# Reordering of VectorE and TensorE work inside the software-pipelined attention step: one top-k round, the context transpose and value averaging, and the probability-value matmuls

A Trainium2 kernel in raw Bass, reviewed for correctness before it was run.

## The reference

~~~python
import numpy as np
import jax
import jax.numpy as jnp
def _softmax(x, axis=-1):
    return jax.nn.softmax(x, axis=axis)
def _gelu(x):
    return jax.nn.gelu(x, approximate=True)
def _silu(x):
    return jax.nn.silu(x)
def _sigmoid(x):
    return jax.nn.sigmoid(x)
def _layernorm(x, axis=-1, eps=1e-05):
    m = jnp.mean(x, axis=axis, keepdims=True)
    v = jnp.var(x, axis=axis, keepdims=True)
    return (x - m) / jnp.sqrt(v + eps)
def _scatter_add(tgt, idx, src, axis=0):
    return tgt.at[idx].add(src)
def _segment_sum(src, seg, n):
    return jax.ops.segment_sum(src, seg, n)
kernel_name = 'mk_decoder_preln_d1_seqx_r4_ef3fed'
def setup_inputs(seed: int=0):
    np.random.seed(seed)
    _w = jnp.asarray
    def _rec_inputs():
        import jax
        import jax.numpy as jnp
        _rk = jax.random.key(seed)
        x = 7.22e-05 + 1 * jax.random.normal(jax.random.fold_in(_rk, 1), (64, 128, 256), jnp.float32)
        _lenS = 128 - jax.random.randint(jax.random.fold_in(_rk, 7), (64,), 0, max(1, 128 // 4) + 1, jnp.int32)
        _lenS2 = 128 - jax.random.randint(jax.random.fold_in(_rk, 8), (64,), 0, max(1, 128 // 4) + 1, jnp.int32)
        _ctx_1024P = jax.random.normal(jax.random.fold_in(_rk, 11), (64, 16, 256), jnp.float32)
        _ctx_1024c = jax.random.dirichlet(jax.random.fold_in(_rk, 511), 0.3 * jnp.ones((16,), jnp.float32), (64, 128))
        _ctx_1024t = jnp.einsum('bsk,bkd->bsd', _ctx_1024c, _ctx_1024P)
        _ctx_1024t = _ctx_1024t * jax.lax.rsqrt(jnp.mean(jnp.square(_ctx_1024t)) + 1e-12) * 0.953939
        ctx_1024 = 4.13588e-05 + 0.999923 * (_ctx_1024t + 0.3 * jax.random.normal(jax.random.fold_in(_rk, 611), (64, 128, 256), jnp.float32))
        return (x, ctx_1024)
    x, ctx_1024 = _rec_inputs()
    def _L0_attn_setup():
        import math
        import jax, jax.numpy as jnp
        import numpy as np
        B, L, D, H = (4, 1024, 256, 16)
        D_K = D // H
        FACTOR = 5
        U = min(max(1, int(FACTOR * math.log(L + 1))), L)
        key = jax.random.key(seed)
        ks = jax.random.split(key, 10)
        s = 1.0 / math.sqrt(D)
        return {'x': jax.random.normal(ks[0], (B, L, D), jnp.float32), 'W_q': jax.random.normal(ks[1], (D, D), jnp.float32) * s, 'b_q': jax.random.normal(ks[2], (D,), jnp.float32) * s, 'W_k': jax.random.normal(ks[3], (D, D), jnp.float32) * s, 'b_k': jax.random.normal(ks[4], (D,), jnp.float32) * s, 'W_v': jax.random.normal(ks[5], (D, D), jnp.float32) * s, 'b_v': jax.random.normal(ks[6], (D,), jnp.float32) * s, 'W_o': jax.random.normal(ks[7], (D, D), jnp.float32) * s, 'b_o': jax.random.normal(ks[8], (D,), jnp.float32) * s, 'k_sample_idx': jax.random.randint(ks[9], (U,), 0, L, jnp.int32)}
    _L0_attn_all = _L0_attn_setup()
    _L0_attn_in = {k: v for k, v in _L0_attn_all.items() if k in ('W_q', 'b_q', 'W_k', 'b_k', 'W_v', 'b_v', 'W_o', 'b_o', 'k_sample_idx')}
    del _L0_attn_all
    def _L0_xattn_setup():
        import jax, jax.numpy as jnp
        import numpy as np
        BETA = 256
        NUM_HEADS = 16
        NORM = (BETA // NUM_HEADS) ** (-0.5)
        key = jax.random.key(seed)
        ks = jax.random.split(key, 6)
        B, N = (4, 512)
        D_in_q = D_in_k = D_in_v = 256
        D_out_k = D_out_v = 256
        q = jax.random.normal(ks[0], (B, N, D_in_q), dtype=jnp.float32)
        k = jax.random.normal(ks[1], (B, N, D_in_k), dtype=jnp.float32)
        v = jax.random.normal(ks[2], (B, N, D_in_v), dtype=jnp.float32)
        Wq = jax.random.normal(ks[3], (D_out_k, D_in_q), dtype=jnp.float32) * D_in_q ** (-0.5)
        Wk = jax.random.normal(ks[4], (D_out_k, D_in_k), dtype=jnp.float32) * D_in_k ** (-0.5)
        Wv = jax.random.normal(ks[5], (D_out_v, D_in_v), dtype=jnp.float32) * D_in_v ** (-0.5)
        return {'q': q, 'k': k, 'v': v, 'Wq': Wq, 'Wk': Wk, 'Wv': Wv}
    _L0_xattn_all = _L0_xattn_setup()
    _L0_xattn_in = {k: v for k, v in _L0_xattn_all.items() if k in ('Wq', 'Wk', 'Wv')}
    del _L0_xattn_all
    def _L0_ffn_setup():
        import jax, jax.numpy as jnp
        import numpy as np
        B, S, D, O, E, K = (2, 512, 256, 256, 8, 2)
        key = jax.random.key(seed)
        ks = jax.random.split(key, 6)
        def w(k, shape, fan_in):
            return jax.random.normal(k, shape, jnp.float32) * fan_in ** (-0.5)
        return {'x': jax.random.normal(ks[0], (B, S, D), jnp.float32), 'gate_w': w(ks[1], (E, D), D), 'gate_b': jnp.zeros((E,), jnp.float32), 'w1': w(ks[2], (E, D, O), D), 'b1': jnp.zeros((E, O), jnp.float32), 'w2': w(ks[3], (E, O, O), O), 'b2': jnp.zeros((E, O), jnp.float32), 'w3': w(ks[4], (E, O, O), O), 'b3': jnp.zeros((E, O), jnp.float32)}
    _L0_ffn_all = _L0_ffn_setup()
    _L0_ffn_in = {k: v for k, v in _L0_ffn_all.items() if k in ('gate_w', 'gate_b', 'w1', 'b1', 'w2', 'b2', 'w3', 'b3')}
    del _L0_ffn_all
    return {'x': x, 'ctx_1024': ctx_1024, 'L0_attn_W_q': _L0_attn_in['W_q'], 'L0_attn_b_q': _L0_attn_in['b_q'], 'L0_attn_W_k': _L0_attn_in['W_k'], 'L0_attn_b_k': _L0_attn_in['b_k'], 'L0_attn_W_v': _L0_attn_in['W_v'], 'L0_attn_b_v': _L0_attn_in['b_v'], 'L0_attn_W_o': _L0_attn_in['W_o'], 'L0_attn_b_o': _L0_attn_in['b_o'], 'L0_attn_k_sample_idx': _L0_attn_in['k_sample_idx'], 'L0_xattn_Wq': _L0_xattn_in['Wq'], 'L0_xattn_Wk': _L0_xattn_in['Wk'], 'L0_xattn_Wv': _L0_xattn_in['Wv'], 'L0_ffn_gate_w': _L0_ffn_in['gate_w'], 'L0_ffn_gate_b': _L0_ffn_in['gate_b'], 'L0_ffn_w1': _L0_ffn_in['w1'], 'L0_ffn_b1': _L0_ffn_in['b1'], 'L0_ffn_w2': _L0_ffn_in['w2'], 'L0_ffn_b2': _L0_ffn_in['b2'], 'L0_ffn_w3': _L0_ffn_in['w3'], 'L0_ffn_b3': _L0_ffn_in['b3']}
def reference(x, ctx_1024, L0_attn_W_q, L0_attn_b_q, L0_attn_W_k, L0_attn_b_k, L0_attn_W_v, L0_attn_b_v, L0_attn_W_o, L0_attn_b_o, L0_attn_k_sample_idx, L0_xattn_Wq, L0_xattn_Wk, L0_xattn_Wv, L0_ffn_gate_w, L0_ffn_gate_b, L0_ffn_w1, L0_ffn_b1, L0_ffn_w2, L0_ffn_b2, L0_ffn_w3, L0_ffn_b3):
    import jax
    import jax.numpy as jnp
    def _L0_attn_ref(x, W_q, b_q, W_k, b_k, W_v, b_v, W_o, b_o, k_sample_idx):
        import math
        import jax, jax.numpy as jnp
        import numpy as np
        B, L, D, H = (4, 1024, 256, 16)
        D_K = D // H
        FACTOR = 5
        U = min(max(1, int(FACTOR * math.log(L + 1))), L)
        b, l, d = x.shape
        Q = (x @ W_q + b_q).reshape(b, l, H, D_K).transpose(0, 2, 1, 3)
        K = (x @ W_k + b_k).reshape(b, l, H, D_K).transpose(0, 2, 1, 3)
        V = (x @ W_v + b_v).reshape(b, l, H, D_K).transpose(0, 2, 1, 3)
        K_sample = K[:, :, k_sample_idx, :]
        QKs = jnp.einsum('bhld,bhud->bhlu', Q, K_sample)
        M = QKs.max(axis=-1) - QKs.mean(axis=-1)
        u = k_sample_idx.shape[0]
        _, top_idx = jax.lax.top_k(M, u)
        Q_sparse = jnp.take_along_axis(Q, top_idx[..., None], axis=2)
        scale = math.sqrt(D_K)
        attn = jax.nn.softmax(jnp.einsum('bhud,bhld->bhul', Q_sparse, K) / scale, axis=-1)
        sparse_out = jnp.einsum('bhul,bhld->bhud', attn, V)
        context = jnp.broadcast_to(V.mean(axis=2, keepdims=True), V.shape)
        b_idx = jnp.arange(b)[:, None, None]
        h_idx = jnp.arange(H)[None, :, None]
        context = context.at[b_idx, h_idx, top_idx].set(sparse_out)
        context = context.transpose(0, 2, 1, 3).reshape(b, l, d)
        return context @ W_o + b_o
    def _L0_xattn_ref(q, k, v, Wq, Wk, Wv):
        import jax, jax.numpy as jnp
        import numpy as np
        BETA = 256
        NUM_HEADS = 16
        NORM = (BETA // NUM_HEADS) ** (-0.5)
        qp = jax.nn.relu(jnp.einsum('bnd,od->bno', q, Wq))
        kp = jax.nn.relu(jnp.einsum('bnd,od->bno', k, Wk))
        vp = jax.nn.relu(jnp.einsum('bnd,od->bno', v, Wv))
        B, N, D = qp.shape
        dh = D // NUM_HEADS
        qh = qp.reshape(B, N, NUM_HEADS, dh)
        kh = kp.reshape(B, N, NUM_HEADS, dh)
        vh = vp.reshape(B, N, NUM_HEADS, vp.shape[-1] // NUM_HEADS)
        E = NORM * jnp.einsum('bqhd,bkhd->bhqk', qh, kh)
        A = jax.nn.softmax(E, axis=-1)
        out = jnp.einsum('bhqk,bkhd->bqhd', A, vh)
        return out.reshape(B, N, -1)
    def _L0_ffn_ref(x, gate_w, gate_b, w1, b1, w2, b2, w3, b3):
        import jax, jax.numpy as jnp
        import numpy as np
        B, S, D, O, E, K = (2, 512, 256, 256, 8, 2)
        probs = jax.nn.softmax(x @ gate_w.T + gate_b, axis=-1)
        _, topi = jax.lax.top_k(probs, K)
        onehot = jax.nn.one_hot(topi, E, dtype=probs.dtype)
        cw = jnp.einsum('bske,bsk->bse', onehot, probs[..., :K])
        out = jnp.zeros(x.shape[:2] + (O,), x.dtype)
        for e in range(E):
            h = jax.nn.relu(x @ w1[e] + b1[e])
            h = jax.nn.relu(h @ w2[e] + b2[e])
            h = h @ w3[e] + b3[e]
            out = out + cw[..., e:e + 1] * h
        return out
    x = x + _L0_attn_ref(_layernorm(x, axis=-1), L0_attn_W_q, L0_attn_b_q, L0_attn_W_k, L0_attn_b_k, L0_attn_W_v, L0_attn_b_v, L0_attn_W_o, L0_attn_b_o, L0_attn_k_sample_idx)
    x = x + _L0_xattn_ref(_layernorm(x, axis=-1), ctx_1024, ctx_1024, L0_xattn_Wq, L0_xattn_Wk, L0_xattn_Wv)
    x = x + _L0_ffn_ref(_layernorm(x, axis=-1), L0_ffn_gate_w, L0_ffn_gate_b, L0_ffn_w1, L0_ffn_b1, L0_ffn_w2, L0_ffn_b2, L0_ffn_w3, L0_ffn_b3)
    return x
_drawn_inputs = setup_inputs
def setup_inputs(seed=0):
    import zlib
    import numpy as np
    out = dict(_drawn_inputs(seed))
    spreads = {'L0_ffn_gate_b': (0.0, 0.1),
     'L0_ffn_b1': (0.0, 0.794),
     'L0_ffn_b2': (0.0, 0.561),
     'L0_ffn_b3': (0.0, 0.386)}
    factors = {'L0_attn_b_q': 3.312, 'L0_attn_b_k': 8.0}
    for name, (base, spread) in spreads.items():
        noise = np.random.default_rng([zlib.crc32(name.encode()), seed]).standard_normal(out[name].shape)
        drawn = base * np.exp(spread * noise) if base else spread * noise
        out[name] = jnp.asarray(drawn.astype(out[name].dtype))
    for name, factor in factors.items():
        out[name] = (out[name] * factor).astype(out[name].dtype)
    return out
~~~

## The kernel before

This version passed the check below.

Parts that the change does not touch are left out, as marked.

~~~python
import concourse.bass as bass
from concourse import mybir
from contextlib import ExitStack
B, L, D, H, U, NE = 64, 128, 256, 16, 34, 8
DH = D // H
NC = D // 128
HQ = 4
NQ = H // HQ
UM = U + 1
HS = 32
TS = 3
TR = TS * 128
NT = (B * L * 2 + NE * (TR - 1)) // TR
RC = B * L + TR
SL = -(-B * L // TR)
RW = D + 2
NOWHERE = float(4 * B * L)
WL = NC * D
WP = 3 * WL + 2 * NC
TB = 3
EPS = 1e-5
GONE = -3.0e38
def decoder_block(nc, x, ctx, wq, bq, wk, bk, wv, bv, wo, bo, sidx, xwqT, xwkT, xwvT,
# ... lines 24 to 27 left out
    ALU, ACT, AX = mybir.AluOpType, mybir.ActivationFunctionType, mybir.AxisListType.X
    st = ExitStack()
    with st:
        def sb(name, shape, dt=f32):
            return st.enter_context(nc.sbuf_tensor(name, shape, dt))
        def sem(name):
            return st.enter_context(nc.semaphore(name))
        bank = [st.enter_context(nc.psum_tensor(f"bank{i}", [128, 512], f32)) for i in range(8)]
        ps_s = {"b": bank[0], "d": bank[1]}
        ps_at = bank[2]
        ps_o = {"b": bank[3], "d": bank[4]}
        m0, m1, m2 = bank[5], bank[6], bank[7]
        ident = sb("ident", [128, 128])
        hmask = sb("hmask", [128, HQ])
        iota8 = sb("iota8", [128, NE])
        kcol = sb("kcol", [128, 1])
        mean_w = sb("mean_w", [128, 128])
        epsc = sb("epsc", [128, 1])
        mhalf = sb("mhalf", [128, 1])
# ... lines 47 to 67 left out
        kbd = {"b": sb("kbd", [128, 2, NC, HQ, L]), "d": sb("xkbd", [128, 2, NC, HQ, L])}
        vh = {"b": sb("vh", [128, 2, H, HS]), "d": sb("xvh", [128, 2, H, HS])}
        mean_v = sb("mean_v", [128, 2, D])
        ksbd = sb("ksbd", [128, NC, HQ, UM])
# ... lines 72 to 83 left out
        xrden = sb("xrden", [128, H])
        ctxa, ctxv, umean = sb("ctxa", [128, D]), sb("ctxv", [128, D]), sb("umean", [128, D])
        ctxT = sb("ctxT", [128, NC, L])
        xn2, xn2T = sb("xn2", [128, D]), sb("xn2T", [128, NC, L])
# ... lines 88 to 127 left out
        x3T = [prT[k][:, :, :].rearrange("p j l -> p (j l)")[:, 0:TR] for k in "bd"]
        h1, h2 = (vh[k][:, :, :, :].rearrange("p c h e -> p c (h e)")[:, :, 0:TR] for k in "bd")
        dest = sb("dest", [128, TB, TS], u32)
        rows_d = nc.dram_tensor("dispatched", (NE * RC + TR, RW), f32, kind="Internal").ap()
        S = {}
# ... lines 133 to 137 left out
        STEPS = B + 8
        PRO, LAST = 5, B // 2
        BODIES = (STEPS + 1) // 2
        ANY = 1 << 20
# ... lines 142 to 167 left out
        HALVES = [range(0, (TS + 1) // 2), range((TS + 1) // 2, TS)]
# ... lines 169 to 250 left out
        CONST, LATE = 11, 13
        @block.gpsimd
        def _(pool):
            pool.memset(mean_w[:, :], 1.0 / L)
            pool.memset(epsc[:, :], EPS)
            pool.memset(mhalf[:, :], -0.5)
            for k in "bd":
                pool.memset(vh[k][:, :, :, :], 0.0).then_inc(s("zeroed"), 1)
            pool.wait_ge(s("zeroed"), 2)
            for k in "bd":
                pool.memset(vh[k][:, :, :, DH:DH + 1], 1.0).then_inc(s("ones_set"), 1)
            pool.wait_ge(s("ones_set"), 2)
            pool.memset(ones[:, :], 1.0)
# ... lines 264 to 281 left out
            def step(u, i, par):
# ... lines 283 to 285 left out
                if on(t):
                    ge(pool, "l_xn", t + 1)
                    pool.tensor_tensor(xall[:, bass.ds(t, 1), :].rearrange("p b n -> p (b n)"),
                                       xall[:, bass.ds(t, 1), :].rearrange("p b n -> p (b n)"),
                                       bo_s[:, :], ALU.add).then_inc(s("c_xb"), 1)
                    j = (i - 1) if par else (i - 2)
                    ge(pool, "k_sel", j + 1)
                    ge(pool, "a_mean", t + 1)
                    ge(pool, "c_context", t)
                    pool.tensor_tensor(umean[:, :].rearrange("p (h d) -> p h d", h=H),
                                       mean_v[:, p, :].rearrange("p (h d) -> p h d", h=H),
                                       nsel[:, p, :].unsqueeze(2).to_broadcast([128, H, DH]),
                                       ALU.mult).then_inc(s("c_umean"), 1)
                j = i - 4
# ... lines 300 to 349 left out
        def _(act):
# ... lines 351 to 358 left out
            def exp(k, t, g):
                ge(act, f"{k}_shifted", 4 * t + g + 1, 4 * B)
                act.activation(pr[k][:, g % 2, :, :], pr[k][:, g % 2, :, :], ACT.Exp, scale=DH ** -0.5).then_inc(s(f"{k}_probs"), 1)
            def copy_T(k, t, g):
                ge(act, f"{k}_probsT", 4 * t + g + 1, 4 * B)
# ... lines 364 to 373 left out
            def step(u, i, par):
                if is_int(u) and u == 3:
                    act.wait_ge(s("late_in"), 16 * LATE)
                q = quads(u)
                tA, pA, tC, pC, tG = u - 1, parity(par, 1), u - 3, parity(par, 3), u - 5
                j = i - 1
                topk = par == 1 and on2(j)
                jF = (i - 3) if par else (i - 4)
                for m in range(8):
                    if m == 0 and on(tA):
# ... lines 384 to 386 left out
                    if m == 1 and on(u - 6):
                        ge(act, "f_turned", u - 5)
                        ge(act, "f_gated", (i - 3) if par else (i - 3), B // 2)
                        act.activation(x3p[:, :, par * L:(par + 1) * L], m2[:, 256:512].rearrange("p (c l) -> p c l", c=NC),
                                       ACT.Copy).then_inc(s("f_x3T"), 1)
# ... lines 392 to 402 left out
                    if m == 2 and on(tA):
                        ge(act, "a_projected", tA + 1)
                        ge(act, "b_scores", 4 * tA - 4, 4 * B)
                        for c in range(NC):
                            last = act.activation(qT["b"][:, pA, c, :], m0[:, c * L:(c + 1) * L], ACT.Identity,
                                                  bias=bq_s[:, c:c + 1])
                        last.then_inc(s("b_queries"), 1)
# ... lines 410 to 413 left out
                    if m == 5 and on(tC):
                        ge(act, "c_ctx_turned", tC + 1)
                        ge(act, "c_out", tC)
                        ge(act, "a_averaged", tA + 1)
                        act.activation(ctxT[:, :, :], two(m1), ACT.Copy).then_inc(s("c_ctxT"), 1)
                    if m == 5 and on(tA):
                        ge(act, "a_averaged", tA + 1)
                        ge(act, "c_umean", tA - 1)
                        act.activation(mean_v[:, pA, :], m1[:, 256:512], ACT.Copy).then_inc(s("a_mean"), 1)
                    if m == 6 and par == 1 and on2(jF):
                        ge(act, "f_gated", jF + 1)
                        ge(act, "f_back", jF)
                        act.activation(lgT[:, :], m1[0:NE, 0:2 * L], ACT.Identity, bias=gb_s[:, 0:1]).then_inc(s("f_lgT"), 1)
                    if m == 6 and on(tC):
                        ge(act, "e_projected", tC + 1)
                        ge(act, "d_keys", tC)
                        act.activation(xkT[:, :, :], two(m2), ACT.Relu).then_inc(s("e_kT"), 1)
                        ge(act, "d_pv", 4 * tC - 4, 4 * B)
                        act.activation(vh["d"][:, pC, :, 0:DH], m2[:, 256:512].rearrange("p (h d) -> p h d", h=H),
                                       ACT.Relu).then_inc(s("d_values"), 1)
                    if m == 7 and on(tC):
                        ge(act, "c_xn_turned", tC + 1)
                        ge(act, "c_queried", tC)
                        act.activation(xn2T[:, :, :], two(m1), ACT.Copy).then_inc(s("c_xnT"), 1)
                    if on(q[m - 2][1]):
                        copy_T(*q[m - 2])
                    if on(q[m][1]):
                        exp(*q[m])
                    if m == 7 and on(tC):
                        ge(act, "c_queried", tC + 1)
                        ge(act, "d_scores", 4 * tC - 4, 4 * B)
                        act.activation(qT["d"][:, pC, :, :], two(m1), ACT.Relu).then_inc(s("d_queries"), 1)
                    if m == 7 and par == 0 and on2(j):
                        ge(act, "k_turned", j + 1)
# ... lines 448 to 476 left out
        def _(dve):
# ... lines 478 to 493 left out
            def quad(k, t, g, between):
# ... lines 495 to 500 left out
                dve.tensor_tensor(pr[k][:, g % 2, :, :], S4, mx[k][:, :].unsqueeze(2).to_broadcast([128, HQ, L]),
                                  ALU.subtract).then_inc(s(f"{k}_shifted"), 1)
            def top_max(j, r):
                ge(dve, "k_mT", j + 1)
                ge(dve, "k_taken", j * 5 + r, ANY)
# ... lines 506 to 518 left out
            def sampled_scores(tA, pA, r, pair):
                ge(dve, "a_scored", 2 * tA + r + 1, 2 * B)
                W4 = smax[:, :].rearrange("p (c r j) -> p c r j", c=NC, r=2)
                V4 = mtok[:, pA, :].rearrange("p (c r j) -> p c r j", c=NC, r=2)
                SS = m0[:, 0:NC * HQ * UM].rearrange("p (c j u) -> p c j u", c=NC, j=HQ)
                dve.reduce_max(W4[:, :, r, :], SS[:, :, :, 0:U], AX).then_inc(s("a_smax"), 1)
# ... lines 525 to 530 left out
            def heads(ap):
                return ap.rearrange("p (h d) -> p h d", h=H)
            def step(u, i, par):
                if is_int(u) and u == 3:
                    dve.wait_ge(s("late_in"), 16 * LATE)
                q = quads(u)
                tA, pA, tC, pC, tG = u - 1, parity(par, 1), u - 3, parity(par, 3), u - 5
                j = i - 1
                topk = par == 1 and on2(j)
                jF = i - 4
                gate = par == 0 and on2(jF)
                for m in range(8):
                    def between():
                        if topk and m == 0:
                            top_max(j, 0)
                        if topk and m == 1:
                            top_taken(j, 1)
                        if topk and m == 2:
                            top_taken(j, 3)
                        if topk and m == 3:
                            ge(dve, "k_sel_turned", j + 1)
                            ge(dve, "c_umean", 2 * j)
                            dve.tensor_copy(sel[:, :, :], m2[:, 0:32].rearrange("p (b h) -> p b h", b=2)).then_inc(s("k_sel1"), 1)
                            dve.tensor_scalar(nsel[:, :, :], m2[:, 0:32].rearrange("p (b h) -> p b h", b=2), -1.0, 1.0,
                                              ALU.mult, ALU.add).then_inc(s("k_sel"), 1)
                    if on(q[m][1]):
                        quad(*q[m], between)
                    else:
                        between()
                    if m == 0 and gate:
                        L8 = m1[:, 0:2 * NE].rearrange("p (b e) -> p b e", b=2)
                        ge(dve, "f_back", jF + 1)
                        dve.reduce_max(gm[:, :], L8, AX).then_inc(s("f_gm"), 1)
                        ge(dve, "f_gm", jF + 1)
                        dve.tensor_tensor(lg[:, :, :], L8, gm[:, :].unsqueeze(2).to_broadcast([128, 2, NE]), ALU.subtract)\
                            .then_inc(s("f_shifted"), 1)
                    if m == 2 and gate:
                        ge(dve, "f_exp", jF + 1)
                        dve.reduce_sum(gs[:, :], pe_[:, :, :], AX).then_inc(s("f_gsum"), 1)
                        ge(dve, "f_gsum", jF + 1)
                        dve.reciprocal(gr[:, :], gs[:, :]).then_inc(s("f_grec"), 1)
                        ge(dve, "f_grec", jF + 1)
                        dve.tensor_tensor(probs[:, :, :], pe_[:, :, :], gr[:, :].unsqueeze(2).to_broadcast([128, 2, NE]),
                                          ALU.mult).then_inc(s("f_p"), 1)
                        ge(dve, "f_p", jF + 1)
                        ge(dve, "dispatched", jF * 64, ANY)
                        dve.tensor_copy(xrow[:, :, :, D + 1], probs[:, :, 0:2]).then_inc(s("f_weigh"), 1)
                        alone(dve)
                        for b in range(2):
                            last = dve.max(pt8[:, b, :], probs[:, b, :])
                        last.then_inc(s("f_top"), 1)
                    if m == 0 and topk:
                        top_taken(j, 0)
                        top_max(j, 1)
                    if m == 1 and topk:
                        top_max(j, 2)
                    if m == 1 and on(tA):
                        ge(dve, "a_kv", tA + 1)
                        ge(dve, "a_sampled", tA)
                        dve.tensor_tensor(ktok[:, :], m0[:, 0:D], bk_s[:, :], ALU.add).then_inc(s("a_ktok"), 1)
                        ge(dve, "b_pv", 4 * tA - 4, 4 * B)
                        dve.tensor_tensor(vh["b"][:, pA, :, 0:DH], heads(m0[:, D:2 * D]), heads(bv_s[:, :]), ALU.add)\
                            .then_inc(s("b_values"), 1)
                    if m == 1 and topk:
                        top_taken(j, 2)
                        top_max(j, 3)
                    if m == 2 and topk:
                        top_max(j, 4)
                        ge(dve, "k_max", j * 5 + 5, ANY)
                        dve.tensor_copy(top2[:, 0:U % 8], top8[:, 0:U % 8]).then_inc(s("k_top2"), 1)
                        ge(dve, "k_top2", j + 1)
                        alone(dve)
                        dve.match_replace(mT[1][:, :], top2[:, :], mT[0][:, :], GONE).then_inc(s("k_taken"), 1)
                        ge(dve, "k_taken", j * 5 + 5, ANY)
                        ge(dve, "k_sel_turned", j)
                        dve.tensor_scalar(selT[:, :], mT[1][:, :], GONE, None, ALU.is_equal).then_inc(s("k_selT"), 1)
                    if m == 3 and on(tC):
                        jC = (i - 1) if par else (i - 2)
                        O = m1[:, :].rearrange("p (h e) -> p h e", h=H)
                        ge(dve, "c_oT_turned", tC + 1)
                        dve.reciprocal(rden[:, :], O[:, :, DH]).then_inc(s("c_rden"), 1)
                        ge(dve, "c_rden", tC + 1)
                        ge(dve, "k_sel", jC + 1)
                        dve.tensor_tensor(wsel[:, :], rden[:, :], sel[:, pC, :], ALU.mult).then_inc(s("c_wsel"), 1)
                        ge(dve, "c_wsel", tC + 1)
                        dve.tensor_tensor(heads(ctxa[:, :]), O[:, :, 0:DH],
                                          wsel[:, :].unsqueeze(2).to_broadcast([128, H, DH]), ALU.mult)\
                            .then_inc(s("c_scaled"), 1)
                        ge(dve, "c_scaled", tC + 1)
                        ge(dve, "c_umean", tC + 1)
                        ge(dve, "c_ctx_turned", tC)
                        dve.tensor_tensor(ctxv[:, :], ctxa[:, :], umean[:, :], ALU.add).then_inc(s("c_context"), 1)
                    if m == 3 and gate:
                        ge(dve, "f_top", jF + 1)
                        alone(dve)
                        for b in range(2):
                            last = dve.max_index(pi8[:, b, :], pt8[:, b, :], probs[:, b, :])
                        last.then_inc(s("f_ti"), 1)
                        ge(dve, "f_ti", jF + 1)
                        dve.tensor_copy(pf2[:, :, :], pi8[:, :, 0:2]).then_inc(s("f_tf"), 1)
                        ge(dve, "f_tf", jF + 1)
                        dve.tensor_tensor(oh[:, :, :, :].rearrange("p b k e -> p (b k) e"),
                                          iota8[:, :].unsqueeze(1).to_broadcast([128, 4, NE]),
                                          pf2[:, :, :].rearrange("p b k -> p (b k)").unsqueeze(2).to_broadcast([128, 4, NE]),
                                          ALU.is_equal).then_inc(s("f_oh"), 1)
                        ge(dve, "f_oh", jF + 1)
                        ge(dve, "f_chosen", jF)
                        dve.tensor_tensor(both[:, :, :], oh[:, :, 0, :], oh[:, :, 1, :], ALU.add).then_inc(s("f_both"), 1)
                    if m == 3 and on(tA):
                        ge(dve, "a_sampled", tA + 1)
                        ge(dve, "a_scored", 2 * tA, 2 * B)
                        dve.tensor_tensor(ksbd[:, :, :, :],
                                          m0[:, 256:256 + NC * UM].rearrange("p (c u) -> p c u", c=NC).unsqueeze(2)
                                          .to_broadcast([128, NC, HQ, UM]),
                                          hmask[:, :].unsqueeze(1).unsqueeze(3).to_broadcast([128, NC, HQ, UM]),
                                          ALU.mult).then_inc(s("a_ksbd"), 1)
                    if m == 4 and on(tG):
                        O = m2[:, :].rearrange("p (h e) -> p h e", h=H)
                        ge(dve, "g_oT_turned", tG + 1)
                        dve.reciprocal(xrden[:, :], O[:, :, DH]).then_inc(s("g_rden"), 1)
                        ge(dve, "g_rden", tG + 1)
                        dve.tensor_tensor(heads(xatt[:, :]), O[:, :, 0:DH],
                                          xrden[:, :].unsqueeze(2).to_broadcast([128, H, DH]), ALU.mult)\
                            .then_inc(s("g_scaled"), 1)
                        ge(dve, "g_scaled", tG + 1)
# ... lines 656 to 662 left out
                    if m == 5 and on(tA):
                        sampled_scores(tA, pA, 0, i if par else i - 1)
                    if m == 5 and on(tC):
                        ge(dve, "c_out", tC + 1)
                        ge(dve, "c_xb", tC + 1)
                        dve.tensor_tensor(tile(tC), m1[:, 0:D], tile(tC), ALU.add).then_inc(s("c_x1"), 1)
                    if m == 5 and on(u):
                        ge(dve, f"x_in{par}", i * 16 + 16, 16 * B)
# ... lines 671 to 679 left out
                    if m == 6 and gate:
                        ge(dve, "f_pos", jF + 1)
                        dve.tensor_tensor(posE[:, :, :], m1[:, 0:2 * NE].rearrange("p (b e) -> p b e", b=2),
                                          row0[:, :].unsqueeze(1).to_broadcast([128, 2, NE]), ALU.add).then_inc(s("f_posE"), 1)
                    if m == 6 and on(tC):
# ... lines 685 to 695 left out
                    if m == 6 and on(tA):
                        sampled_scores(tA, pA, 1, i if par else i - 1)
                    if m == 6 and gate:
                        ge(dve, "f_posE", jF + 1)
# ... lines 700 to 730 left out
            dve.wait_ge(s("t_counted"), 1)
            link(dve.tensor_tensor(pad0[:, :], m1[:, 0:NE], row0[:, :], ALU.add))
            link(dve.tensor_copy(cnt[:, :], m1[:, 0:NE]))
            dve.tensor_copy(pad_i[:, :], pad0[:, :]).then_inc(s("t_pads"), 1)
            link(dve.tensor_tensor(cmpS[:, :, :], cnt[:, :].unsqueeze(2).to_broadcast([128, NE, SL]),
# ... lines 736 to 783 left out
        def _(pe):
            mm = nc.tensor.matmul
            def scores(k, t, g, p):
                c, r = g // 2, g % 2
# ... lines 788 to 791 left out
                ge(pe, f"{k}_shifted", 4 * t + g, 4 * B)
                mm(ps_s[k][:, :], qT[k][rows, p, c, :], kbd[k][rows, p, c, :, :].rearrange("p j l -> p (j l)"),
                   start=True, stop=True).then_inc(s(f"{k}_scores"), 1)
            def turn_probs(k, t, g):
                ge(pe, f"{k}_probs", 4 * t + g + 1, 4 * B)
                if k == "b":
                    ge(pe, "d_prT", 4 * (t - 2) + g, 4 * B)
                    if is_int(t):
                        ge(pe, "b_prT", 4 * t + g, 4 * B)
                else:
                    ge(pe, "b_prT", 4 * (t + 2) + g + 1, 4 * B)
                    if is_int(t):
# ... lines 804 to 806 left out
                last.then_inc(s(f"{k}_probsT"), 1)
            def pv(k, t, g, p):
                ge(pe, f"{k}_prT", 4 * t + g + 1, 4 * B)
                if g == 0:
                    ge(pe, f"{k}_values", t + 1)
                    ge(pe, f"{k}_oT", t)
                for j in range(HQ):
                    last = mm(ps_o[k][HS * j:HS * j + HS, g * L:(g + 1) * L], vh[k][:, p, HQ * g + j, :], prT[k][:, j, :],
                              start=True, stop=True, skip_group_check=True)
                last.then_inc(s(f"{k}_pv"), 1)
            def turn(dst, src, n=NC):
                for c in range(n):
                    last = nc.tensor.transpose(dst[:, c * L:(c + 1) * L], src[:, c * 128:(c + 1) * 128], ident[:, :])
                return last
            def rows_out(dst, w, src):
                for c in range(NC):
                    for k in range(NC):
                        last = mm(dst[:, c * L:(c + 1) * L], w[:, k, c * 128:(c + 1) * 128], src[:, k, :],
                                  start=(k == 0), stop=(k == NC - 1))
                return last
# ... lines 827 to 829 left out
            def step(u, i, par):
                if is_int(u) and u == 3:
                    pe.wait_ge(s("late_in"), 16 * LATE)
                q = quads(u)
                tA, pA, tC, pC, tG = u - 1, parity(par, 1), u - 3, parity(par, 3), u - 5
                j = i - 1
                topk = par == 1 and (not is_int(j) or 0 <= j < B // 2)
                for m in range(8):
                    k, t, g = q[m]
                    if on(t):
                        scores(k, t, g, par)
                    if m == 0 and on(tA):
                        ge(pe, "l_xn", tA + 1)
                        ge(pe, "a_m", 2 * tA, 2 * B)
                        turn(m0, xn[:, pA, :]).then_inc(s("a_transposed"), 1)
                    if m == 0 and par == 0 and on2(i - 4):
                        ge(pe, "f_lgT", i - 4 + 1)
                        ge(pe, "d_queries", u - 3)
                        alone(pe)
                        for b in range(2):
                            last = nc.tensor.transpose(m1[:, b * NE:(b + 1) * NE], lgT[:, b * L:(b + 1) * L], ident[0:NE, 0:NE])
                        last.then_inc(s("f_back"), 1)
                    if m == 1 and on(tA):
                        ge(pe, "a_xnT", tA + 1)
                        for k in range(NC):
                            last = mm(m0[:, :], xnT[:, k, :], wkv_s[:, k, :], start=(k == 0), stop=(k == NC - 1))
                        last.then_inc(s("a_kv"), 1)
                    if m == 1 and on(q[-2][1]):
                        pv(*q[-2], 1 - par)
                    if m == 2 and on(tA):
                        ge(pe, "a_ktok", tA + 1)
                        ge(pe, "b_values", tA + 1)
                        rows_out(m0, wq_s, xnT).then_inc(s("a_projected"), 1)
                    if m == 2 and on(tC):
                        ge(pe, "b_oT", tC + 1)
                        ge(pe, "d_queries", tC)
                        if par == 0 and on2(i - 4):
                            ge(pe, "f_shifted", i - 4 + 1)
                        turn(m1, oT["b"][:, :, :].rearrange("p g l -> p (g l)"), NQ).then_inc(s("c_oT_turned"), 1)
                    if m == 3 and topk:
                        ge(pe, "k_selT", j + 1)
                        ge(pe, "e_cT", tC + 1)
                        alone(pe)
                        nc.tensor.transpose(m2[:, 0:32], selT[:, :], ident[0:32, 0:32]).then_inc(s("k_sel_turned"), 1)
                    if m == 3 and on(tA):
                        ge(pe, "b_queries", tA + 1)
                        turn(m0, ktok)
                        for c in range(NC):
                            last = mm(m0[:, 256 + c * UM:256 + (c + 1) * UM], ktok[:, c * 128:(c + 1) * 128], samp[:, :],
                                      start=True, stop=True)
                        last.then_inc(s("a_sampled"), 1)
                    if m == 4 and on(tG):
                        ge(pe, "d_oT", tG + 1)
                        ge(pe, "e_cT", tC + 1)
                        if topk:
                            ge(pe, "k_sel", j + 1)
                        turn(m2, oT["d"][:, :, :].rearrange("p g l -> p (g l)"), NQ).then_inc(s("g_oT_turned"), 1)
                    if m == 4 and on(tC):
                        ge(pe, "c_context", tC + 1)
                        turn(m1, ctxv).then_inc(s("c_ctx_turned"), 1)
                    if m == 4 and on(tA):
                        ge(pe, "a_mean", tA)
                        ge(pe, "b_values", tA + 1)
                        mm(m1[:, 256:512].rearrange("p (h d) -> p h d", h=H), mean_w[:, :], vh["b"][:, pA, :, 0:DH],
                           start=True, stop=True).then_inc(s("a_averaged"), 1)
                    if m == 6 and on(tC):
                        ge(pe, "g_scaled", tG + 1)
                        ge(pe, "e_cT", tC + 1)
                        if topk:
                            ge(pe, "k_sel", j + 1)
                        rows_out(m2, xwk_s, cT)
                        for k in range(NC):
                            last = mm(m2[:, 256:512], cT[:, k, :], xwv_s[:, k, :], start=(k == 0), stop=(k == NC - 1))
                        last.then_inc(s("e_projected"), 1)
                    if m in (5, 6) and on(tA):
                        r = m - 5
                        if r == 0:
                            ge(pe, "a_kT", tA + 1)
                            ge(pe, "a_ksbd", tA + 1)
                        else:
                            ge(pe, "a_m", 2 * tA + 1, 2 * B)
                        rows = slice(64 * r, 64 * r + 64)
                        for c in range(NC):
                            last = mm(m0[:, c * HQ * UM:(c + 1) * HQ * UM], qT["b"][rows, pA, c, :],
                                      ksbd[rows, c, :, :].rearrange("p j u -> p (j u)"), start=True, stop=True)
                        last.then_inc(s("a_scored"), 1)
                    if m == 6 and par == 1 and on2(i - 3):
                        ge(pe, "f_x3T", i * 2 - 4)
                        ge(pe, "c_x1", tC + 1)
                        for k in range(NC):
                            last = mm(m1[0:NE, 0:2 * L], gw_s[:, k, :], x3p[:, k, :], start=(k == 0), stop=(k == NC - 1))
                        last.then_inc(s("f_gated"), 1)
                    if m == 6 and par == 0 and on2(i - 4):
                        ge(pe, "f_both", i - 4 + 1)
                        ge(pe, "f_before", i - 4 + 1)
                        ge(pe, "f_before0", i - 4 + 1)
                        ge(pe, "c_x1", tC + 1)
                        P8 = m1[:, 0:2 * NE]
                        mm(P8, ones[:, :], before[:, :, :].rearrange("p b e -> p (b e)"), start=True, stop=False)
                        mm(P8, tri[:, :], both[:, :, :].rearrange("p b e -> p (b e)"), start=False, stop=True)\
                            .then_inc(s("f_pos"), 1)
                    if m == 7 and on(tC):
                        ge(pe, "c_xn", tC + 1)
                        if par == 1 and on2(i - 3):
                            ge(pe, "f_lgT", i - 3 + 1)
                        if par == 0 and on2(i - 4):
                            ge(pe, "f_posE", i - 4 + 1)
                        turn(m1, xn2).then_inc(s("c_xn_turned"), 1)
                    if on(q[m - 3][1]) and m != 1:
                        pv(*q[m - 3], par if m >= 3 else 1 - par)
                    if on(q[m - 2][1]):
                        turn_probs(*q[m - 2])
                    if m == 0 and on(u - 6):
                        ge(pe, "f_xn", u - 5)
                        ge(pe, "e_kT", tC)
                        ge(pe, "d_values", tC)
                        ge(pe, "g_scaled", tG)
                        if topk:
                            ge(pe, "k_mT", j + 1)
                        turn(m2[:, 256:512], xn3[:, par, :]).then_inc(s("f_turned"), 1)
                    if m == 1 and on(tC):
                        jC = (i - 1) if par else (i - 2)
                        ge(pe, f"ctx_in{pC}", jC * 16 + 16, 16 * B)
                        ge(pe, "e_kT", tC)
                        ge(pe, "d_values", tC)
                        ge(pe, "f_x3T", u - 5)
                        if topk:
                            ge(pe, "k_mT", j + 1)
                        turn(m2, cin[:, pC, :]).then_inc(s("e_transposed"), 1)
                    if m == 5 and on(tC):
                        ge(pe, "c_ctxT", tC + 1)
                        ge(pe, "a_mean", tA + 1)
                        for k in range(NC):
                            last = mm(m1[:, 0:D], ctxT[:, k, :], wo_s[:, k, :], start=(k == 0), stop=(k == NC - 1))
                        last.then_inc(s("c_out"), 1)
                    if m == 7 and on(tC):
                        ge(pe, "c_xnT", tC + 1)
                        rows_out(m1, xwq_s, xn2T).then_inc(s("c_queried"), 1)
                    if m == 7 and par == 0 and on2(j):
                        ge(pe, "a_m", j * 4 + 4, 2 * B)
                        ge(pe, "e_kT", tC + 1)
                        ge(pe, "d_values", tC + 1)
                        ge(pe, "g_scaled", tG + 1)
                        nc.tensor.transpose(m2[0:32, 0:L], mtok[:, :, :].rearrange("p b h -> p (b h)"), ident[:, :])\
                            .then_inc(s("k_turned"), 1)
            run_bodies(pe, step)
            pe.wait_ge(s("f_chosen"), B // 2)
            pe.wait_ge(s("f_posE"), B // 2)
            pe.wait_ge(s("d_queries"), B)
            mm(m1[:, 0:NE], ones[:, :], chosen[:, :], start=True, stop=True).then_inc(s("t_counted"), 1)
            def weights(q, layer):
                return wt[:, q, layer * WL:(layer + 1) * WL].rearrange("p (k n) -> p k n", k=NC)
            def turn_rows(i, q):
                pe.wait_ge(s(f"tile_in{q}"), tiles_in(i, q))
                for c in range(NC):
                    ge(pe, "x_T", i * 2 + c - 1, ANY)
                    for sub in range(TS):
                        last = nc.tensor.transpose(bank[6 + c][:, sub * 128:(sub + 1) * 128],
                                                   xs[:, q, sub, c * 128:(c + 1) * 128], ident[:, :])
                    last.then_inc(s("x_turned"), 1)
            def layer1(i, q):
                ge(pe, "x_T", i * 2 + 2, ANY)
                for c in range(NC):
                    ge(pe, f"h1_{c}", i, ANY)
                    for k in range(NC):
                        last = mm(bank[c][:, 0:TR], weights(q, 0)[:, k, c * 128:(c + 1) * 128], x3T[k],
                                  start=(k == 0), stop=(k == NC - 1))
                    last.then_inc(s("h1_out"), 1)
            def tile(i, q):
                if is_int(i) and i == 0:
                    turn_rows(0, 0)
                    layer1(0, 0)
                more = not is_int(i) or i + 1 < NT
                if more:
                    turn_rows(i + 1, (q + 1) % TB)
                ge(pe, "h1_0", i + 1, ANY)
                ge(pe, "h1_1", i + 1, ANY)
                for c in range(NC):
                    ge(pe, f"h2_{c}", i, ANY)
                    for k in range(NC):
                        last = mm(bank[2 + c][:, 0:TR], weights(q, 1)[:, k, c * 128:(c + 1) * 128], h1[:, k, :],
                                  start=(k == 0), stop=(k == NC - 1))
                    last.then_inc(s("h2_out"), 1)
                if more:
# ... lines 1014 to 1016 left out
                for hf, subs in enumerate(HALVES):
                    ge(pe, "y_sum", i * 2 + hf - 1, ANY)
                    for t, sub in enumerate(subs):
                        for k in range(NC):
                            rows = slice(sub * 128, (sub + 1) * 128)
                            last = mm(bank[4 + hf][:, t * D:(t + 1) * D], h2[:, k, rows], weights(q, 2)[:, k, :],
                                      start=(k == 0), stop=(k == NC - 1))
                    last.then_inc(s("h3_out"), 1)
            run_tiles(pe, tile, 1)
_OUT = ((B, L, D), "float32")
def kernel(**inputs):
# ... lines 1028 to 1034 left out
    data = {"x": a["x"], "ctx": a["ctx_1024"], "wq": a[p + "W_q"], "bq": a[p + "b_q"], "wk": a[p + "W_k"],
# ... lines 1036 to 1046 left out
            "iota8_d": np.tile(np.arange(8, dtype=np.float32), (128, 1)),
# ... lines 1048 to 1050 left out
            "row0_d": np.tile(RC * np.arange(NE, dtype=np.float32), (128, 1)),
            "steps_d": np.tile(TR * np.arange(SL, dtype=np.float32), (128, 1)),
            "upto_d": np.tile(np.tril(np.ones((NE, NE), np.float32)), (128, 1, 1)),
            "tiles_d": np.tile(np.arange(NT, dtype=np.float32), (128, 1))}
    nc = bacc.Bacc("TRN2", target_bir_lowering=False, num_devices=1)
    arrays, args = {}, []
    for name, v in data.items():
        arrays[f"in_{name}"] = v
        args.append(nc.dram_tensor(f"in_{name}", v.shape, mb.dt.from_np(v.dtype), kind="ExternalInput").ap())
    args.append(nc.dram_tensor("out_0", _OUT[0], mb.dt.float32, kind="ExternalOutput").ap())
# ... lines 1061 to 1064 left out
~~~

## The change

The change shortens stalls in the eight-slot step by issuing work where its inputs are already available. On VectorE, the biased key tile is produced before the third top-k maximum, so TensorE gets `a_ktok` sooner. On TensorE, the probability-value matmuls and the turning of probabilities go ahead of the context transpose and value averaging in slot 4. In slot 7, the probability-value matmuls go ahead of the transpose of `xn2`. The arithmetic and the semaphore names stay the same.

~~~diff
--- before.py
+++ after.py
@@ -581,14 +581,14 @@
                         last.then_inc(s("f_top"), 1)
                     if m == 0 and topk:
                         top_taken(j, 0)
                         top_max(j, 1)
-                    if m == 1 and topk:
-                        top_max(j, 2)
                     if m == 1 and on(tA):
                         ge(dve, "a_kv", tA + 1)
                         ge(dve, "a_sampled", tA)
                         dve.tensor_tensor(ktok[:, :], m0[:, 0:D], bk_s[:, :], ALU.add).then_inc(s("a_ktok"), 1)
+                        if topk:
+                            top_max(j, 2)
                         ge(dve, "b_pv", 4 * tA - 4, 4 * B)
                         dve.tensor_tensor(vh["b"][:, pA, :, 0:DH], heads(m0[:, D:2 * D]), heads(bv_s[:, :]), ALU.add)\
                             .then_inc(s("b_values"), 1)
                     if m == 1 and topk:
@@ -883,16 +883,8 @@
                         ge(pe, "e_cT", tC + 1)
                         if topk:
                             ge(pe, "k_sel", j + 1)
                         turn(m2, oT["d"][:, :, :].rearrange("p g l -> p (g l)"), NQ).then_inc(s("g_oT_turned"), 1)
-                    if m == 4 and on(tC):
-                        ge(pe, "c_context", tC + 1)
-                        turn(m1, ctxv).then_inc(s("c_ctx_turned"), 1)
-                    if m == 4 and on(tA):
-                        ge(pe, "a_mean", tA)
-                        ge(pe, "b_values", tA + 1)
-                        mm(m1[:, 256:512].rearrange("p (h d) -> p h d", h=H), mean_w[:, :], vh["b"][:, pA, :, 0:DH],
-                           start=True, stop=True).then_inc(s("a_averaged"), 1)
                     if m == 6 and on(tC):
                         ge(pe, "g_scaled", tG + 1)
                         ge(pe, "e_cT", tC + 1)
                         if topk:
@@ -927,17 +919,17 @@
                         P8 = m1[:, 0:2 * NE]
                         mm(P8, ones[:, :], before[:, :, :].rearrange("p b e -> p (b e)"), start=True, stop=False)
                         mm(P8, tri[:, :], both[:, :, :].rearrange("p b e -> p (b e)"), start=False, stop=True)\
                             .then_inc(s("f_pos"), 1)
+                    if on(q[m - 3][1]) and m != 1:
+                        pv(*q[m - 3], par if m >= 3 else 1 - par)
                     if m == 7 and on(tC):
                         ge(pe, "c_xn", tC + 1)
                         if par == 1 and on2(i - 3):
                             ge(pe, "f_lgT", i - 3 + 1)
                         if par == 0 and on2(i - 4):
                             ge(pe, "f_posE", i - 4 + 1)
                         turn(m1, xn2).then_inc(s("c_xn_turned"), 1)
-                    if on(q[m - 3][1]) and m != 1:
-                        pv(*q[m - 3], par if m >= 3 else 1 - par)
                     if on(q[m - 2][1]):
                         turn_probs(*q[m - 2])
                     if m == 0 and on(u - 6):
                         ge(pe, "f_xn", u - 5)
@@ -955,8 +947,16 @@
                         ge(pe, "f_x3T", u - 5)
                         if topk:
                             ge(pe, "k_mT", j + 1)
                         turn(m2, cin[:, pC, :]).then_inc(s("e_transposed"), 1)
+                    if m == 4 and on(tC):
+                        ge(pe, "c_context", tC + 1)
+                        turn(m1, ctxv).then_inc(s("c_ctx_turned"), 1)
+                    if m == 4 and on(tA):
+                        ge(pe, "a_mean", tA)
+                        ge(pe, "b_values", tA + 1)
+                        mm(m1[:, 256:512].rearrange("p (h d) -> p h d", h=H), mean_w[:, :], vh["b"][:, pA, :, 0:DH],
+                           start=True, stop=True).then_inc(s("a_averaged"), 1)
                     if m == 5 and on(tC):
                         ge(pe, "c_ctxT", tC + 1)
                         ge(pe, "a_mean", tA + 1)
                         for k in range(NC):
~~~

## The check

The check is the build for the chip, then a run in the instruction-level simulator with its race detector on. The run must end, and the outputs must be finite and agree with the reference within bounds. The ways it can end:

A. it passes
B. a data race: two accesses to the same memory (SBUF, PSUM or DRAM) that nothing orders, a PSUM bank conflict among them
C. a semaphore race: a wait that different increments can meet, or an increment or clear that is not ordered with a wait and can change what the wait sees
D. deadlock or hang: instructions wait on each other for ever, whether the build finds the cycle, the simulator stops, or the run times out
E. NaN or inf turns up in an output or on the way
F. wrong values: finite, but they differ from the reference by more than the check allows
G. a read of memory that was never written or still holds another tile's data, or an access out of bounds
H. the build refuses the kernel: no space, an operand or instruction that the hardware rules do not allow, or a check of the builder such as low-precision accumulation
I. the chip stops the program with an error

## The review, before the run

**TensorE, slot 4.** `turn(m1, ctxv)` and the averaging matmul now follow `pv(*q[1])` and `turn_probs(*q[2])`.
- The moved code keeps its waits `c_context`, `a_mean` and `b_values`.
- VectorE reads bank m1 as `O` in slot 3. Its last step increments `c_context`, so the rewrite of m1 stays ordered behind that read.
- `pv(q[1])` needs the ScalarE copy of slot 3, and `turn_probs(q[2])` needs the `exp` of slot 2. Neither depends on `c_ctx_turned` or `a_averaged`, which ScalarE first awaits in slot 5. No cycle forms.
- No other slot-4 work writes m1 between the old place and the new one.

**TensorE, slot 7.** `pv(q[4])` now precedes `turn(m1, xn2)`.
- It needs the `copy_T` of ScalarE's slot 6. That slot waits on `e_projected` and, in odd steps, `f_gated`, both issued in TensorE's slot 6.
- `pv` writes `ps_o` (banks 3 and 4), not m1. Safe.

**VectorE, order of the top-k rounds.** The rounds still run 0 to 4 in sequence. `top_max(j, 2)` follows `top_taken(j, 1)` and precedes `top_taken(j, 2)`. The key add between them touches only `ktok`, m0 and `bk_s`. In the steady loop this is safe.

**VectorE, guard of the moved round.** This place deserves the least trust. The old guard was `if m == 1 and topk:`. The call now sits under `if m == 1 and on(tA):` with `if topk:` inside, so it needs both conditions.

The two ranges differ:
- `topk = par == 1 and on2(j)` with `j = i - 1`. TensorE spells out the range as `0 <= j < B // 2`. So it holds for i = 1 to 32.
- With par = 1, u = 2i + 1 and `tA = u - 1` = 2i. `on(tA)` needs tA < 64, so it holds only up to i = 31.

First pair: j = 0, i = 1, tA = 2, both hold. Last pair: j = 31, i = 32, u = 65, tA = 64. `topk` is true and `on(tA)` is false.

Body 32 is real work: `LAST = B // 2` is 32 and `BODIES` is 36. It must be an unrolled drain body with integer indices, since `on(u)` has to be false at u = 64. `top_max(31, 2)` is therefore never emitted.

**Counts.** `k_max` must gain five per pair, as `ge(dve, "k_max", j * 5 + 5, ANY)` shows.
- After pairs 0 to 30 it stands at 155. Rounds 0 and 1 of pair 31 bring it to 157.
- `top_taken(31, 2)` is next. Its body is not shown, but it must consume round 2's maximum and so presumably waits for 158.
- Even if it did not wait, round 3 and round 4 reach only 159. The visible wait in slot 2 asks for 31 * 5 + 5 = 160.
- `ANY` is 1 << 20, so the target is not capped. Only VectorE's own later instructions could raise `k_max`, so VectorE stops.

Consequences: `k_selT` never reaches 32, TensorE stops in slot 3 at `ge(pe, "k_selT", j + 1)`, and ScalarE and GpSimd starve behind it. The expert phase never starts.

**Could something else fail first?** Bodies 1 to 31 emit all five rounds. The TensorE moves keep their waits, so no race appears earlier. Shapes, dtypes and operands are unchanged, so the build has nothing new to refuse. No wrong value reaches a comparison, because the run does not end.

**Numerics.** Unchanged in every emitted instruction.

Chances: A 3%, B 2%, C 1%, D 91%, E 0.5%, F 1%, G 0.5%, H 0.5%, I 0.5%.

Forecast: D

## The result

The version deadlocked.

~~~text
DeadlockException: Deadlock detected!
simulate(): machine quiescent with 6 timeline(s) still parked — deadlock:
  core 0 I-1260: parked on SemWait { wait: SyncWait { sync_type: semaphore, id: 130, ant_name: Some("k_sel"), wait_mode: sem_ge_imm, wait_value: Some(32), wait_reg: None }, receive_overhead_ns: 8 }
  core 0 I-2487: parked on SemWait { wait: SyncWait { sync_type: semaphore, id: 159, ant_name: Some("b_shifted"), wait_mode: sem_ge_imm, wait_value: Some(254), wait_reg: None }, receive_overhead_ns: 8 }
  core 0 I-2489: parked on DeviceAcquire { device: Engine { engine: Activation, component: WAIT_STAGE }, role: OTHER, parts: DeviceParts { mask: 65535, mode: 0 } }
  core 0 I-261: parked on SemWait { wait: SyncWait { sync_type: semaphore, id: 108, ant_name: Some("g_x2"), wait_mode: sem_ge_imm, wait_value: Some(61), wait_reg: None }, receive_overhead_ns: 0 }
  core 0 I-4510: parked on SemWait { wait: SyncWait { sync_type: semaphore, id: 211, ant_name: Some("k_max"), wait_mode: sem_ge_imm, wait_value: Some(158), wait_reg: None }, receive_overhead_ns: 11 }
  core 0 I-7343: parked on SemWait { wait: SyncWait { sync_type: semaphore, id: 213, ant_name: Some("k_selT"), wait_mode: sem_ge_imm, wait_value: Some(32), wait_reg: None }, receive_overhead_ns: 12 }
  Core 0: DVE waits for an instruction of its own.
  The program has branches, so an instruction said to be still to come may never run.
  Core 0: DVE is stuck at I-4510 (EventSemaphore, just before kernel.py:511): k_max (Sem211) is 157 and must be >= 158. DVE I-4515 (Max, kernel.py:507) would add 1, but comes 3 instructions after this wait, on the same engine; 1 more instruction would add to it.
  Core 0: ACT is stuck at I-2487 (Activation, kernel.py:361): b_shifted (Sem159) is 253 and must be >= 254. DVE I-4523 (TensorTensor, kernel.py:501) would add 1, but comes 8 instructions after I-4510, where DVE is stuck; 2 more instructions would add to it.
  Core 0: PE is stuck at I-7343 (EventSemaphore, just before kernel.py:873): k_selT (Sem213) is 31 and must be >= 32. DVE I-4535 (TensorScalarPtr, kernel.py:606) would add 1, but comes 15 instructions after I-4510, where DVE is stuck.
  Core 0: SP is stuck at I-261 (EventSemaphore, just before kernel.py:217): g_x2 (Sem108) is 60 and must be >= 61. DVE I-4566 (TensorTensor, kernel.py:656) would add 1, but comes 33 instructions after I-4510, where DVE is stuck; 3 more instructions would add to it.
[cut]
~~~

## The repair

A later version passed the same check. Against the failing version:

~~~diff
--- before.py
+++ after.py
@@ -576,18 +576,20 @@
                         ge(dve, "dispatched", jF * 64, ANY)
                         dve.tensor_copy(xrow[:, :, :, D + 1], probs[:, :, 0:2]).then_inc(s("f_weigh"), 1)
                         alone(dve)
                         for b in range(2):
                             last = dve.max(pt8[:, b, :], probs[:, b, :])
                         last.then_inc(s("f_top"), 1)
                     if m == 0 and topk:
                         top_taken(j, 0)
                         top_max(j, 1)
+                    if m == 1 and topk and not on(tA):
+                        top_max(j, 2)
                     if m == 1 and on(tA):
                         ge(dve, "a_kv", tA + 1)
                         ge(dve, "a_sampled", tA)
                         dve.tensor_tensor(ktok[:, :], m0[:, 0:D], bk_s[:, :], ALU.add).then_inc(s("a_ktok"), 1)
                         if topk:
                             top_max(j, 2)
                         ge(dve, "b_pv", 4 * tA - 4, 4 * B)
                         dve.tensor_tensor(vh["b"][:, pA, :, 0:DH], heads(m0[:, D:2 * D]), heads(bv_s[:, :]), ALU.add)\
                             .then_inc(s("b_values"), 1)
~~~

## Why

The cause is the new guard on the third top-k round. Before the change, VectorE issued it under `if m == 1 and topk:`. Afterwards `top_max(j, 2)` sits inside `if m == 1 and on(tA):` and needs both conditions.

The two conditions end at different trips:
- `topk = par == 1 and on2(j)` with `j = i - 1`. TensorE writes the same range as `0 <= j < B // 2`, so the last pair is j = 31, at i = 32.
- `tA = u - 1`. At i = 32 with par = 1, u is 65 and tA is 64. There are 64 batches, so `on(tA)` is false.

Pairs 0 to 30 come with tA = 2 to 62, and all five rounds are emitted. For pair 31 the third round's `top_max` is never written into the program.

The counts match the message. Pairs 0 to 30 leave `k_max` at 31 * 5 = 155. Rounds 0 and 1 of pair 31 raise it to 157. VectorE then reaches `top_taken(j, 2)`, which parks: "k_max (Sem211) is 157 and must be >= 158", and 158 is 31 * 5 + 3. In code order this wait stands before `top_max(j, 3)` and `top_max(j, 4)`, on the same engine. These are the "Max" three instructions later and the "1 more instruction". The increment that belonged before the wait does not exist, so "DVE waits for an instruction of its own".

The other engines are held by VectorE:
- TensorE stands at `ge(pe, "k_selT", j + 1)` with 31 against 32. The increment comes from the `tensor_scalar` into `selT`, fifteen instructions after VectorE's wait.
- ScalarE stands at `b_shifted` with 253 against 254. The value 254 is 4 * 63 + 1 + 1, so it is an `exp` for t = 63, g = 1. The subtraction it needs comes eight instructions after VectorE's wait.
- SP waits for `g_x2`, also raised by VectorE further on.
- The parked wait for `k_sel` at 32 fits GpSimd's `ge(pool, "k_sel", j + 1)`. The printed message does not name that engine.

The repair adds `if m == 1 and topk and not on(tA):` with `top_max(j, 2)` under it. Every `topk` trip now emits the round exactly once: after the key add where `on(tA)` holds, and alone where it does not. In both cases it precedes `top_taken(j, 2)`. Pair 31 thus makes its third increment and really computes its third maximum, so this is a cure and not a looser wait. Both added lines belong to it.

The moved TensorE blocks in slots 4 and 7 have no part in the fault. They are untouched by the repair, and the repaired version passed with them in place.

The bodies of `on`, `on2`, `top_max` and `top_taken` are left out. Their effect is inferred from the visible ranges and confirmed by the counts in the message. The message is cut, and nothing shown tells whether the new order saves time.

## On a chip

The program itself lacks an increment, so on a chip VectorE would wait at `k_max` for ever and the kernel would hang. This rests on the code and on the Trainium skill's page "Debugging Trainium Hangs", which lists unsatisfiable semaphore waits as a cause of hangs; no chip run is shown.

## The review in hindsight

The forecast was right, and the cause, trip and count agree with the tool's message. The deciding step was comparing the ranges of the old and new guards at their ends: "Last pair: j = 31, i = 32, u = 65, tA = 64. `topk` is true and `on(tA)` is false."

The count that followed, "Rounds 0 and 1 of pair 31 bring it to 157", gave the value reported. The review presumed from a body it could not read that the next `top_taken` waits for 158, and the message confirmed it. It also argued from the visible `j * 5 + 5` wait that the stop would come even without that presumption.

Its clearing of the TensorE moves was borne out, since the repaired version keeps them and passes. It also placed TensorE's stop at `ge(pe, "k_selT", j + 1)`, as reported.

## What to carry to other kernels

When a statement moves into another block of a software-pipelined step, compare the old and new guards at the first and the last trip. Stages with different lags switch off at different trips, so the steady loop can be right while a drain trip loses the statement. Then recount the increments of every semaphore the moved statement raises against each wait on it, counting those that can come before that wait. One missing increment can leave an engine waiting for its own later instruction and stop every engine behind it.
